# A change to a kernel

A Trainium2 kernel in raw Bass. Each change is traced through the code before it is run; then its result is given, and at the end why.

## The inputs

The reference program's inputs, by name, type and shape:

~~~text
x: float32 [8, 256, 1024]
ctx_4096: float32 [8, 256, 1024]
L0_xattn_conv_w: float32 [1, 2, 7]
L0_xattn_bn_gamma: float32 [1]
L0_xattn_bn_beta: float32 [1]
L0_ffn_A: float32 [8, 16, 1024]
L0_ffn_B: float32 [8, 1024, 16]
L0_ffn_Wr: float32 [8, 1024]
L0_ffn_br: float32 [8]
L1_ffn_W_base: float32 [1024, 1024]
L1_ffn_b_base: float32 [1024]
L1_ffn_W_router: float32 [8, 1024]
L1_ffn_A_stack: float32 [8, 16, 1024]
L1_ffn_B_stack: float32 [8, 1024, 16]
~~~

## The kernel

This version passes the check below. Parts that the changes do not touch are left out, as marked.

~~~python
from contextlib import ExitStack
import concourse.bass as bass
from concourse import mybir
ALU = mybir.AluOpType
ACT = mybir.ActivationFunctionType
AX_X = mybir.AxisListType.X
F32 = mybir.dt.float32
F16 = mybir.dt.float16
BF16 = mybir.dt.bfloat16
U8 = mybir.dt.uint8
P = 128
B = 8
C = 256
D = 1024
CH = C // P
DC = D // P
NT = B * CH
HALF = 512
TOP = 154
TAPS = 7
H = 8
R = 16
HR = H * R
WA = HR + H
EPS_LN = 1e-5
EPS_BN = 1e-5
WS = 64.0
LORA = 2.0
KS = 1.0 / 256.0
WINDOW = 8
AIM = 149.6
QUANTILE, DENSITY = 0.213, 0.39
NEAR_ENOUGH = 13.0
FOLDS = 4
LINKS_A_ROUND = 70
TAKEN = -3.4028234663852886e38
def rounds(eng, n):
    yield 0
    if n > 1:
        with eng.Fori(1, n) as i:
            yield i
def after(tile):
    pair, slot = tile
    return (pair, 1) if slot == 0 else (pair + 1, 0)
def count(tile):
    return tile[0] + 1
def build_kernel(nc, x, ctx_in, conv_w, bn_gamma, bn_beta, A0, B0, Wr0, br0, W_base, b_base, Wr1, A1, B1, out):
    stack = ExitStack()
    with stack:
        def sb(name, shape, dt=F32, scope=stack):
            return scope.enter_context(nc.sbuf_tensor(name, shape, dt))
        def ps(name, shape, scope, dt=F32):
            return scope.enter_context(nc.psum_tensor(name, shape, dt))
        def sem(name):
            return stack.enter_context(nc.semaphore(name))
        def sems(name, n=2):
            return [sem(f"{name}{i}") for i in range(n)]
        base_hi = sb("base_hi", [P, DC, D], F16)
        base_lo = sb("base_lo", [P, DC, D], F16)
# ... lines 60 to 78 left out
def phase_channels(nc, sb, ps, sem, sems, env):
    x, ctx_in, W_base = env["x"], env["ctx_in"], env["W_base"]
    ident, ones, minus_half = env["ident"], env["ones"], env["minus_half"]
    mask, mean_x, rstd_x, coef, dcoef = (env[k] for k in ("mask", "mean_x", "rstd_x", "coef", "dcoef"))
    const_ready, small_in = env["const_ready"], env["small_in"]
    scope = ExitStack()
    with scope:
# ... lines 86 to 161 left out
        def into_down(i, c0, c1):
            d = {"hi": down_hi[i], "lo": down_lo[i]}
            return lambda part, half: d[part][:, 4 * half:4 * half + 4, c0:c1]
        def into_up(i):
            d = {"hi": up_hi[i], "lo": up_lo[i]}
            return lambda part, half: d[part][:, half * HALF:(half + 1) * HALF].rearrange("p (c n) -> p c n", c=4)
        items = []
        for i, (a, w, bm) in enumerate(((env["A0"], env["Wr0"], env["B0"]), (env["A1"], env["Wr1"], env["B1"]))):
# ... lines 170 to 173 left out
        for n, item in enumerate(items):
            per_slot[n % 2] += 16 * (DC if item[4] == "up" else 1)
            arrived.append(per_slot[n % 2])
        def steps(eng, step, links=None):
            for b in (0, 1):
                step(0, b, b, True, True)
            if links is not None:
                entry = links["base"] + links["n"]
            with eng.Fori(1, B // 2 - 1) as g:
                if links is not None:
                    links["base"], links["n"] = entry + (g - 1) * LINKS_A_ROUND, 0
                for j in range(2):
                    step(g, j, 2, True, True)
            if links is not None:
                assert links["n"] == LINKS_A_ROUND, links["n"]
                links["base"], links["n"] = entry + (B // 2 - 2) * LINKS_A_ROUND, 0
            step(B // 2 - 1, 0, 2, True, True)
            step(B // 2 - 1, 1, 2, True, False)
            step(B // 2, 0, 2, False, False)
            step(B // 2, 1, 2, False, False)
        def before(g, j):
            return (g, 0) if j == 1 else (g - 1, 1)
        def next_to(g, j):
            return (g, 1) if j == 0 else (g + 1, 0)
        block = scope.enter_context(nc.Block())
        @block.sync
        def _(sp):
            sp.dma_start(taps[:, :], env["conv_w"].rearrange("a c t -> (a c t)").partition_broadcast(P)).then_inc(taps_in, 16)
            sp.dma_start(env["br_bc"][:, :], env["br0"].partition_broadcast(P)).then_inc(small_in, 16)
            sp.dma_start(env["bias_bc"][:, :], env["b_base"].partition_broadcast(P)).then_inc(small_in, 16)
            sp.dma_start(bn[:, 0:1], env["bn_gamma"].partition_broadcast(P)).then_inc(small_in, 16)
            sp.dma_start(bn[:, 1:2], env["bn_beta"].partition_broadcast(P)).then_inc(small_in, 16)
            def load_weights(n):
                src, rows, _, _, kind = items[n]
                s = n % 2
                sp.wait_ge(w_turned[s], n // 2)
                if kind == "up":
                    for c in range(DC):
                        sp.dma_start(w_in[s][:, c * P:(c + 1) * P].rearrange("p (h r) -> p h r", h=H),
                                     src[:, c]).then_inc(w_loaded[s], 16)
                else:
                    sp.dma_start(w_in[s][0:rows, :], src).then_inc(w_loaded[s], 16)
            def load(b, j, first=False):
                for h in range(CH):
                    if not first:
                        sp.wait_ge(c_turned, 4 * b - 4)
                    sp.dma_start(c_in[j][h][:, :], ctx_in[b, h * P:(h + 1) * P, :]).then_inc(c_loaded[j][h], 16)
                for h in range(CH):
                    if not first:
                        sp.wait_ge(x_normed, CH * b - CH)
                    sp.dma_start(x_in[j][h][:, :], x[b, h * P:(h + 1) * P, :]).then_inc(x_loaded[j][h], 16)
            for n in range(2):
                load_weights(n)
            load(1, 1, True)
            load_weights(2)
            load(2, 0)
            for n in range(3, len(items)):
                load_weights(n)
            load(3, 1)
            with sp.Fori(2, B // 2) as g:
                for j in range(2):
                    load(2 * g + j, j)
        @block.scalar
        def _(act):
# ... lines 238 to 248 left out
            def count(g, j, i, behind=2, here=False):
# ... lines 250 to 253 left out
                last.then_inc(counted[j], 1)
                if behind < 2 and here and 4 * j + i < len(items):
                    hi_parts(4 * j + i)
            def copy_keys(b, j):
                for n in range(4):
                    act.wait_ge(c_turned, 4 * b + n + 1)
                    act.activation(keys[j][:, 2 * n:2 * n + 2, :],
                                   c_ps[:, (n % 2) * HALF:(n % 2 + 1) * HALF].rearrange("p (u c) -> p u c", u=2),
                                   ACT.Copy, scale=KS).then_inc(keys_copied, 1)
            def copy_x(b, j, groups):
                for n in groups:
                    act.wait_ge(x_turned, 4 * b + n + 1)
                    act.activation(xt[j][:, 2 * n:2 * n + 2, :],
                                   x_ps[:, (n % 2) * HALF:(n % 2 + 1) * HALF].rearrange("p (u c) -> p u c", u=2),
                                   ACT.Copy).then_inc(xt_copied, 1)
            def step(g, j, behind, here, ahead):
                b = 2 * g + j
                old = behind >= 1 and (here or j == 0)
                if here:
                    act.wait_ge(keys_copied, 4 * b + 4)
                    count(g, j, 0, behind, here)
                if old:
                    count(*before(g, j), 4)
                if here:
                    count(g, j, 1, behind, here)
                    if behind >= 2:
                        act.wait_ge(split, b - 1)
                    copy_x(b, j, (0, 1, 2))
                    count(g, j, 2, behind, here)
                    copy_x(b, j, (3,))
                if here:
                    count(g, j, 3, behind, here)
                if old:
                    act.wait_ge(proven, b)
                    act.dma_start(mask[:, b - 1, :, :], taken[:, :, :]).then_inc(mask_stored, 16)
                if ahead:
                    copy_keys(b + 1, (j + 1) % 2)
                if not here and j == 1:
                    for u in range(DC):
                        act.wait_ge(crucial_done, DC * (B - 1) + u + 1)
                        last = act.activation(compared[0][:, u, :], cruc[:, u, :], ACT.Copy,
                                              accum_out=maps[:, 0, 1, B - 1, 1 + u:2 + u])
                    last.then_inc(last_summed, 1)
# ... lines 297 to 303 left out
        def _(pool):
# ... lines 305 to 318 left out
            def square(g, j):
                for h in range(CH):
                    wait_alone(pool, const_ready, (c_loaded[j][h], 16 * g + 16), (moments, 2 * g + j))
                    pool.tensor_tensor(c_sq[h][:, :], c_in[j][h][:, :], c_in[j][h][:, :], ALU.mult).then_inc(squared, 1)
            def root(b, j):
                wait_alone(pool, const_ready, (spread, b + 1))
                pool.tensor_tensor(sd[j][:, :], v1[j][:, :], half_power[:, :], ALU.pow).then_inc(rooted, 1)
# ... lines 326 to 335 left out
            def normalise(b, j):
                wait_alone(pool, const_ready, (x_shift, 3 * b + 3), (x_turned, 4 * b), (x_summed, b))
                for h in range(CH):
                    pool.tensor_scalar(xn[h][:, :], x_in[j][h][:, :], rs[:, h:h + 1], shift[:, h:h + 1], ALU.mult,
                                       ALU.add).then_inc(x_normed, 1)
            def gather(b):
                wait_alone(pool, const_ready, (split, b + 1))
                pool.tensor_copy(maps[:, 0, 0, b, 1:1 + DC], largest[:, 0, :]).then_inc(mapped, 1)
                pool.tensor_copy(maps[:, 1, 0, b, 1:1 + DC], largest[:, 1, :]).then_inc(mapped, 1)
                if isinstance(b, int) and b == B - 1:
                    return
                width = C // 2
                for n in range(FOLDS - 1):
# ... lines 349 to 354 left out
            def step(g, j, behind, here, ahead):
                b = 2 * g + j
                if ahead:
                    square(*next_to(g, j))
                    scale_and_shift(b + 1)
                if behind >= 2:
                    gather(b - 2)
                if ahead:
                    normalise(b + 1, (j + 1) % 2)
                    root(b + 1, (j + 1) % 2)
# ... lines 365 to 373 left out
        def _(pe):
# ... lines 375 to 384 left out
            def turn(b, n, dst, src, turned, copied, first=False):
                if not (first and n < 2):
                    pe.wait_ge(copied, 4 * b + n - 1)
                for u in range(2):
# ... lines 389 to 392 left out
            def turn_x(b, groups, first=False):
                pe.wait_ge(x_normed, CH * b + CH)
                for n in groups:
                    turn(b, n, x_ps, xn, x_turned, xt_copied, first)
            def turn_keys(g, j, groups, first=False):
                for h in range(CH):
                    pe.wait_ge(c_loaded[j][h], 16 * g + 16)
                for n in groups:
                    turn(2 * g + j, n, c_ps, c_in[j], c_turned, keys_copied, first)
# ... lines 402 to 413 left out
            def sum_x(b, chunks):
                for c in chunks:
                    for h in range(CH):
                        last = pe.matmul(sum_ps[:, bass.ds(DC * b + c, 1)], xn[h][:, c * P:(c + 1) * P], ones[:, 0:1],
                                         start=(h == 0), stop=(h == CH - 1))
                if DC - 1 in chunks:
                    last.then_inc(x_summed, 1)
            def step(g, j, behind, here, ahead):
                b = 2 * g + j
                weights = range(4 * b, min(4 * b + 4, len(items))) if behind < 2 else ()
                for n in weights[0:1]:
                    turn_weights(n)
                if here:
                    turn_x(b, (0, 1), behind == 0)
                for n in weights[1:2]:
                    turn_weights(n)
                if ahead:
                    sum_keys(b + 1, (j + 1) % 2, behind == 0)
                if here:
                    sum_x(b, range(DC // 2))
                    turn_x(b, (2, 3))
                    sum_x(b, range(DC // 2, DC))
                for n in weights[2:3]:
                    turn_weights(n)
                if ahead:
                    turn_keys(*next_to(g, j), (0, 1))
                for n in weights[3:4]:
                    turn_weights(n)
                if behind >= 1 and (here or j == 0):
                    pe.wait_ge(proof, b)
                    pe.matmul(any_ps[:, :], ones[:, :], n_wrong[:, :], start=True, stop=True).then_inc(proved, 1)
                if ahead:
                    turn_keys(*next_to(g, j), (2, 3))
# ... lines 447 to 464 left out
        def _(dve):
            dve.wait_ge(taps_in, 16)
            dve.wait_ge(const_ready, 16)
            LEAD = 2 * TAPS
            for ch in range(2):
                for t in range(TAPS):
                    w = taps[:, ch * TAPS + t:ch * TAPS + t + 1]
                    if t == 0:
                        ins = dve.tensor_scalar(band[ch][:, :], wide[:, 0:384], w, None, ALU.mult)
                    else:
                        ins = dve.scalar_tensor_tensor(band[ch][:, :], wide[:, t:t + 384], w, band[ch][:, :],
                                                       ALU.mult, ALU.add)
                    ins.then_inc(chain, 1)
                    dve.wait_ge(chain, ch * TAPS + t + 1)
            def lo_parts(n):
                _, _, cols, dest, _ = items[n]
                dve.wait_ge(w_hi, n + 1)
                for half in range(2):
                    src = w_ps[:, half * HALF:(half + 1) * HALF].rearrange("p (c n) -> p c n", c=4)[:, :, 0:cols]
                    last = dve.scalar_tensor_tensor(dest("lo", half), src, WS, dest("hi", half), ALU.mult, ALU.subtract)
                last.then_inc(w_split, 1)
# ... lines 486 to 488 left out
            def link(ins, between=None):
                links["n"] += 1
                own = links["base"] + links["n"]
                ins.then_inc(chain, 1)
                if between is not None:
                    next(between, None)
                wait_alone(dve, const_ready, (chain, own))
# ... lines 496 to 502 left out
            def first_aim_end(b, j):
                dve.wait_ge(rooted, b + 1)
                dve.tensor_scalar(gain[j][:, :], sd[j][:, :], -1.0 / (C * DENSITY), None, ALU.mult)
                dve.scalar_tensor_tensor(lower[j][:, :], sd[j][:, :], QUANTILE, m1[j][:, :], ALU.mult,
                                         ALU.subtract).then_inc(aimed[j], 1)
            def steer_by(g, j, i, between=None):
# ... lines 509 to 522 left out
                for _ in between or ():
                    pass
            def level_of(g, j):
                dve.wait_ge(counted[j], 5 * g + 5)
                dve.tensor_scalar(rank[:, :], signs[j][:, :], -0.5, TOP - C / 2.0, ALU.mult, ALU.add)
                link(dve.tensor_scalar(level[:, :], lower[j][:, :], -1.0, None, ALU.mult))
            def put_away(j):
                for u in range(DC):
                    last = dve.scalar_tensor_tensor(shut[u][:, :], keys[j][:, u, :], level[:, u:u + 1],
                                                    keys[j][:, u, :], ALU.is_ge, ALU.subtract, reverse1=True)
                link(last)
            def nearest():
                for u in range(DC):
                    dve.max(near[:, u, :], shut[u][:, :])
                    yield
            def crucial(j):
                for u in range(DC):
                    dve.tensor_tensor_reduce(out=cruc[:, u, :], in0=taken[:, u, :], in1=xt[j][:, u, :], scale=1.0,
                                             scalar=TAKEN, op0=ALU.mult, op1=ALU.max,
                                             accum_out=largest[:, 0, u:u + 1]).then_inc(crucial_done, 1)
                    yield
# ... lines 544 to 551 left out
            def end_key(b):
                link(dve.tensor_tensor(pick[:, :, :], order[:, :, :].broadcast_to([P, DC, 8]),
                                       rank[:, :].unsqueeze(2).broadcast_to([P, DC, 8]), ALU.is_equal))
                link(dve.tensor_tensor(pick[:, :, :], pick[:, :, :], near[:, :, :], ALU.mult))
                link(dve.tensor_reduce(last_key[:, :], pick[:, :, :], AX_X, ALU.add))
                dve.wait_ge(mask_stored, 16 * b)
# ... lines 558 to 564 left out
            def prove():
                dve.tensor_scalar(wrong[:, :], reached[:, :], float(TOP), None, ALU.not_equal, ALU.add,
                                  accum_out=n_wrong[:, :]).then_inc(proof, 1)
# ... lines 568 to 604 left out
            def step(g, j, behind, here, ahead):
                b = 2 * g + j
                prev = before(g, j)
                old = behind >= 1 and (here or j == 0)
                if behind >= 2:
                    wait_alone(dve, const_ready, (xt_copied, 4 * b - 4), (mapped, 3 * b - 5))
                if old:
                    steer_by(*prev, 3, crucial(j) if behind >= 2 else None)
                elif behind >= 2:
                    for _ in crucial(j):
                        pass
                weights = range(4 * b, min(4 * b + 3, len(items))) if behind < 2 else ()
                if behind == 1 and 4 * b - 1 < len(items):
                    lo_parts(4 * b - 1)
                if ahead:
                    x_statistics(*next_to(g, j))
                if here:
                    steer_by(g, j, 0, subcrucial(j, DC * (b - 2)) if behind >= 2 else None)
                    for n in weights[0:1]:
                        lo_parts(n)
                elif behind >= 2:
                    for _ in subcrucial(j, DC * (b - 2)):
                        pass
                if old:
                    level_of(*prev)
                    put_away(prev[1])
                if here:
                    steer_by(g, j, 1, nearest() if old else None)
                    for n in weights[1:2]:
                        lo_parts(n)
                elif old:
                    for _ in nearest():
                        pass
                if old:
                    end_key(b - 1)
                    for _ in reach(prev[1], range(DC // 2)):
                        pass
                if here:
                    steer_by(g, j, 2)
                    for n in weights[2:3]:
                        lo_parts(n)
                if old:
                    for _ in reach(prev[1], range(DC // 2, DC)):
                        pass
                if old:
                    prove()
                if ahead:
                    first_aim(b + 1, (j + 1) % 2)
                if old:
                    settle(b - 1, prev[1])
                if ahead:
                    first_aim_end(b + 1, (j + 1) % 2)
# ... lines 657 to 661 left out
            def then(ins):
                t["n"] += 1
                ins.then_inc(tail, 1)
                dve.wait_ge(tail, t["n"])
# ... lines 666 to 677 left out
            N = float(B * D)
# ... lines 679 to 694 left out
            then(dve.tensor_tensor(dcoef[:, :], coef[:, 0, :], coef[:, 1, :], ALU.subtract))
def since(eng, *waits):
    for s, v in waits:
        if not (isinstance(v, int) and v <= 0):
            eng.wait_ge(s, v)
def wait_alone(eng, settled, *waits):
    waits = [(s, v if isinstance(v, int) else eng.to_reg(v)) for s, v in waits]
    eng.wait_ge(settled, 1)
    since(eng, *waits)
def product(pe, acc, pairs, first=True, final=True):
    for n, (w, m) in enumerate(pairs):
        last = pe.matmul(acc, w, m, start=(first and n == 0), stop=(final and n == len(pairs) - 1))
    return last
class Norm:
    def __init__(self, name, sb, sem, scope, resid, ident, minus_half, settled, turned_ps, slots):
# ... lines 710 to 721 left out
    def vector_stats(self, dve, t, updated=None):
        if updated is not None:
            wait_alone(dve, self.settled, updated)
        for k in range(2):
            last = dve.bn_stats(self.stats[:, k, :], self.resid[:, t, k * HALF:(k + 1) * HALF])
        last.then_inc(self.part_stats, 1)
        wait_alone(dve, self.settled, (self.part_stats, t + 1))
        dve.bn_aggr(self.mv[:, :], self.stats[:, :, :]).then_inc(self.stats_ready, 1)
    def pool_rstd(self, pool, t):
        wait_alone(pool, self.settled, (self.stats_ready, t + 1), (self.normed, t))
        pool.tensor_scalar(self.ve[:, :], self.mv[:, 1:2], EPS_LN, None, ALU.add).then_inc(self.eps_added, 1)
        pool.wait_ge(self.eps_added, t + 1)
        pool.tensor_tensor(self.rstd[:, :], self.ve[:, :], self.minus_half[:, 0:1], ALU.pow).then_inc(self.rstd_ready, 1)
    def vector_norm(self, dve, t):
        since(dve, (self.stats_ready, t + 1), (self.rstd_ready, t + 1), (self.turned, t))
        dve.tensor_scalar(self.xn[:, :], self.resid[:, t, :], self.mv[:, 0:1], self.rstd[:, :],
                          ALU.subtract, ALU.mult).then_inc(self.normed, 1)
    def tensor_turn(self, pe, t, *area_free):
        since(pe, (self.normed, t + 1), *area_free)
        for c in range(DC):
            last = pe.transpose(self.turned_ps[:, c * P:(c + 1) * P], self.xn[:, c * P:(c + 1) * P], self.ident[:, :])
        last.then_inc(self.turned, 1)
    def scalar_hi(self, act, t, s, used):
        since(act, (self.turned, t + 1), used)
        act.activation(self.hi[s][:, :], self.turned_ps[:, :], ACT.Copy).then_inc(self.hi_ready, 1)
    def vector_lo(self, dve, t, s):
        dve.wait_ge(self.hi_ready, t + 1)
        dve.tensor_tensor(self.lo[s][:, :], self.turned_ps[:, :], self.hi[s][:, :], ALU.subtract).then_inc(self.lo_ready, 1)
    def pairs(self, s, hi, lo, chunks=range(DC)):
        out = []
        for c in chunks:
            x_hi, x_lo = self.hi[s][:, c * P:(c + 1) * P], self.lo[s][:, c * P:(c + 1) * P]
            out += [(x_hi, hi(c)), (x_hi, lo(c)), (x_lo, hi(c))]
        return out
def upto(v):
    return min(v, NT) if isinstance(v, int) else v
def phase_stream(nc, sb, ps, sem, sems, env):
    resid, ident, ctx_in, W_base = (env[k] for k in ("resid", "ident", "ctx_in", "W_base"))
    base_hi, base_lo, bias_bc = env["base_hi"], env["base_lo"], env["bias_bc"]
    down_hi, down_lo, up_hi, up_lo = (env[k] for k in ("down_hi", "down_lo", "up_hi", "up_lo"))
# ... lines 762 to 765 left out
    with scope:
# ... lines 767 to 769 left out
        q_small = ps("q_small", [P, HALF], scope)
        bank = [ps(f"bank{i}", [P, HALF], scope) for i in range(3)]
        F0, L0, L1, F1, Q0, Q1 = (bank[i % 3] for i in range(6))
        def norm(name, slots):
            return Norm(name, sb, sem, scope, resid, ident, env["minus_half"], settled, turned_ps, slots)
        gate = sb("gate", [P, DC, P], F32, scope)
        prod = sb("prod", [P, D], F32, scope)
        x_loaded = sems("r_x_loaded")
        gate_ready, gate_turned, multiplied, x_added = (
            sem(n) for n in ("gate_ready", "gate_turned", "multiplied", "x_added"))
        nl, nq, nf = norm("nl", 1), norm("nq", 1), norm("nf", 2)
        l_logit, l_e, l_score = (sb(f"l_{n}", [P, H], F32, scope) for n in ("logit", "e", "score"))
        f_e, f_m8, f_rest, f_kept, f_comb = (sb(f"f_{n}", [P, H], F32, scope) for n in ("e", "m8", "rest", "kept", "comb"))
        l_nmax, l_tot, l_inv, q_nmax, q_tot, q_inv, f_nmax, f_den, f_inv = (
            sb(n, [P, 1], F32, scope) for n in ("l_nmax", "l_tot", "l_inv", "q_nmax", "q_tot", "q_inv",
                                                "f_nmax", "f_den", "f_inv"))
        l_low, f_low = (sb(n, [P, HR], F32, scope) for n in ("l_low", "f_low"))
        l_low_hi, l_low_lo, f_low_hi, f_low_lo = (
            sb(n, [P, HR], F16, scope) for n in ("l_low_hi", "l_low_lo", "f_low_hi", "f_low_lo"))
        q_e = sb("q_e", [P, C], F32, scope)
        e_hi, e_lo = (sb(n, [P, C], F16, scope) for n in ("e_hi", "e_lo"))
        c_in = [sb(f"q_c_in{h}", [P, D], F32, scope) for h in range(CH)]
        part = sb("ctx_parts", [P, 4, CH * D], F16, scope)
        v_hi, v_lo = (part[:, k, :].rearrange("p (h d) -> p h d", h=CH) for k in (0, 1))
        k_hi, k_lo = (part[:, k, :].rearrange("p (c n) -> p c n", c=DC) for k in (2, 3))
        c_loaded = sems("q_c_loaded")
        k_turned, k_hi_ready, k_lo_ready, v_hi_ready, v_lo_ready = (
            sem(f"{n}") for n in ("k_turned", "k_hi_ready", "k_lo_ready", "v_hi_ready", "v_lo_ready"))
        l_projected, l_max, l_exp, l_scaled, l_turned, l_hi, l_lo = (
            sem(f"l_{n}") for n in ("projected", "max", "exp", "scaled", "turned", "hi", "lo"))
        f_projected, f_max, f_exp, f_scaled, f_turned, f_hi, f_lo, f_biased, f_stored = (
            sem(f"f_{n}") for n in ("projected", "max", "exp", "scaled", "turned", "hi", "lo", "biased", "stored"))
        q_scored, q_max, q_exp, q_inverse, q_turned, q_hi, q_lo = (
            sem(f"q_{n}") for n in ("scored", "max", "exp", "inverse", "turned", "hi", "lo"))
        l_full, l_added, q_full, q_added, f_full, f_added = (
            sem(n) for n in ("l_full", "l_added", "q_full", "q_added", "f_full", "f_added"))
        l_chain, f_chain = sem("l_chain"), sem("f_chain")
        L_LINKS, F_LINKS = 3, 9
        def steps(eng, step):
            for n in range(4):
                step(n // 2, n % 2, n)
            with eng.Fori(2, NT // 2 - 2) as g:
                for s in range(2):
                    step(g, s, 2 * g + s)
            for n in range(NT - 4, NT + 3):
                step(n // 2, n % 2, n)
        def of_three_on(g, s, n):
            return n + 3, g + 1 + s, 1 - s
        def there(t):
            return not isinstance(t, int) or 0 <= t < NT
        b_in = [sb(f"b_in{s}", [P, D], F32, scope) for s in range(2)]
        b_ps = (F0, f_small)
        b_loaded = sems("b_loaded")
        b_turned, b_hi, b_lo = (sem(f"b_{n}") for n in ("turned", "hi", "lo"))
        def base_block(n, place):
            return range(3 * n + place, min(3 * n + place + 1, DC)) if isinstance(n, int) else ()
        def base_part(part, o, half):
            return part[:, 4 * half:4 * half + 4, o * P:(o + 1) * P]
        block = scope.enter_context(nc.Block())
        @block.sync
        def _(sp):
            def load_x(t, batch, half):
                sp.wait_ge(x_loaded[half], 16 * batch)
                sp.dma_start(resid[:, t, :], x[batch, half * P:(half + 1) * P, :]).then_inc(x_loaded[half], 16)
            def step(g, s, n):
                if there(n + 4):
                    load_x(n + 4, g + 2, s)
                for place in range(3):
                    for o in base_block(n, place):
                        sp.wait_ge(b_turned, o - 1 if o > 1 else 0)
                        sp.dma_start(b_in[o % 2][:, :], W_base[o * P:(o + 1) * P, :]).then_inc(b_loaded[o % 2], 16)
                if s == 1 and there(n + 1):
                    for h in range(CH):
                        since(sp, (k_turned, 2 * g + h + 1), (v_hi_ready, 2 * g + h + 1), (v_lo_ready, 2 * g + h + 1))
                        sp.dma_start(c_in[h][:, :], ctx_in[g + 1, h * P:(h + 1) * P, :]).then_inc(c_loaded[h], 16)
                if there(n - 3):
                    sp.wait_ge(f_added, 2 * (n - 3) + 2)
                    sp.dma_start(out[n - 3], resid[:, n - 3, :]).then_inc(f_stored, 16)
            for t in range(4):
                load_x(t, t // 2, t % 2)
            for h in range(CH):
                sp.dma_start(c_in[h][:, :], ctx_in[0, h * P:(h + 1) * P, :]).then_inc(c_loaded[h], 16)
            steps(sp, step)
            sp.wait_ge(f_stored, 16 * NT)
        @block.gpsimd
        def _(pool):
            def step(g, s, n):
                if there(n - 2):
                    nf.pool_rstd(pool, n - 2)
                if s == 1 and there(n):
                    for h in range(CH):
                        wait_alone(pool, settled, (v_hi_ready, 2 * g + h + 1))
                        pool.tensor_tensor(v_lo[:, h, :], c_in[h][:, :], v_hi[:, h, :], ALU.subtract).then_inc(v_lo_ready, 1)
                if there(n - 2):
                    wait_alone(pool, settled, (nf.normed, n - 1))
                    r = resid[:, n - 2, :]
                    pool.tensor_tensor(r, r, bias_bc[:, :], ALU.add).then_inc(f_biased, 1)
                if there(n):
                    nq.pool_rstd(pool, n)
                if there(n + 2):
                    nl.pool_rstd(pool, n + 2)
            nl.pool_rstd(pool, 0)
            nl.pool_rstd(pool, 1)
            steps(pool, step)
        @block.tensor
        def _(pe):
            def project(nx, s, i, small, free, done, t):
                since(pe, (nx.lo_ready, t + 1), free)
                product(pe, small[:, 0:WA], nx.pairs(s, lambda c: down_hi[i][:, c, :], lambda c: down_lo[i][:, c, :])
                        ).then_inc(done, 1)
            def rise(i, acc, cols, low_hi, low_lo, first):
                return product(pe, acc[:, :], [(low_hi[:, :], up_hi[i][:, cols]), (low_hi[:, :], up_lo[i][:, cols]),
                                               (low_lo[:, :], up_hi[i][:, cols])], first)
            def base(s, acc, cols, chunks):
                product(pe, acc[:, :], nf.pairs(s, lambda c: base_hi[:, c, cols], lambda c: base_lo[:, c, cols], chunks),
                        0 in chunks, False)
            def turn_keys(g, h, *free):
                since(pe, (c_loaded[h], 16 * g + 16), *free)
                for c in range(DC):
                    last = pe.transpose(turned_ps[:, c * P:(c + 1) * P], c_in[h][:, c * P:(c + 1) * P], ident[:, :])
                last.then_inc(k_turned, 1)
            def turn_gate(t, *free):
                since(pe, (gate_ready, t + 1), *free)
                for c in range(DC):
                    last = pe.transpose(turned_ps[:, c * P:(c + 1) * P], gate[:, c, :], ident[:, :])
                last.then_inc(gate_turned, 1)
            def turn_base(o):
                pe.wait_ge(b_loaded[o % 2], 16 * (o // 2) + 16)
                pe.wait_ge(b_lo, o)
                for c in range(DC):
                    last = pe.transpose(b_ps[c // 4][:, (c % 4) * P:(c % 4 + 1) * P], b_in[o % 2][:, c * P:(c + 1) * P],
                                        ident[:, :])
                last.then_inc(b_turned, 1)
            def step(g, s, n):
                m, k, fs = n - 1, n - 3, (s + 1) % 2
                L, Q, F = there(n), there(m), there(k)
                left, right = slice(0, HALF), slice(HALF, D)
                if F and isinstance(k, int) and k == 0:
                    pe.wait_ge(b_lo, DC)
                if F:
                    project(nf, fs, 1, f_small, (f_lo, k), f_projected, k)
                if L:
                    project(nl, 0, 0, l_small, (l_lo, n), l_projected, n)
                if there(n + 1):
                    nl.tensor_turn(pe, n + 1, (nq.lo_ready, n))
                for o in base_block(n, 0):
                    turn_base(o)
                if F:
                    since(pe, (f_added, 2 * k))
                    base(fs, F0, left, range(DC))
                if there(n + 3):
                    turn_gate(n + 3, (nl.lo_ready, n + 2))
                if F:
                    pe.wait_ge(f_scaled, k + 1)
                    pe.transpose(f_small[:, 256:256 + P], f_low[:, :], ident[:, :]).then_inc(f_turned, 1)
                if L:
                    pe.wait_ge(l_scaled, n + 1)
                    pe.transpose(l_small[:, 256:256 + P], l_low[:, :], ident[:, :]).then_inc(l_turned, 1)
                if Q:
                    since(pe, (nq.lo_ready, m + 1), (k_lo_ready, 2 * (g if s else g - 1) + 2), (q_lo, m))
                    product(pe, q_small[:, 0:C], nq.pairs(0, lambda c: k_hi[:, c, :], lambda c: k_lo[:, c, :])
                            ).then_inc(q_scored, 1)
                for o in base_block(n, 1):
                    turn_base(o)
                if F:
                    pe.wait_ge(f_lo, k + 1)
                    rise(1, F0, left, f_low_hi, f_low_lo, False).then_inc(f_full, 1)
                if L:
                    since(pe, (l_lo, n + 1), (q_added, 2 * (n - 2) + 1))
                    rise(0, L0, left, l_low_hi, l_low_lo, True).then_inc(l_full, 1)
                    since(pe, (q_added, 2 * (n - 2) + 2))
                    rise(0, L1, right, l_low_hi, l_low_lo, True).then_inc(l_full, 1)
                if there(n - 2):
                    nf.tensor_turn(pe, n - 2, (multiplied, upto(n + 4)), (nl.lo_ready, upto(n + 2)), (nq.lo_ready, upto(n)))
                if F:
                    pe.wait_ge(f_added, 2 * k + 1)
                    base(fs, F1, right, range(DC // 2))
                if Q:
                    pe.wait_ge(q_exp, m + 1)
                    for j in range(CH):
                        last = pe.transpose(q_small[:, C + j * P:C + (j + 1) * P], q_e[:, j * P:(j + 1) * P], ident[:, :])
                    last.then_inc(q_turned, 1)
                if s == 0 and there(n):
                    turn_keys(g, 0, (nf.lo_ready, n - 1), (multiplied, upto(n + 4)), (nl.lo_ready, upto(n + 2)))
                if F:
                    base(fs, F1, right, range(DC // 2, DC))
                    rise(1, F1, right, f_low_hi, f_low_lo, False).then_inc(f_full, 1)
                if s == 0 and there(n):
                    turn_keys(g, 1, (k_lo_ready, 2 * g + 1))
                for o in base_block(n, 2):
                    turn_base(o)
                if Q:
                    since(pe, (q_lo, m + 1), (v_lo_ready, 2 * (g if s else g - 1) + 2))
                    for i, (acc, cols) in enumerate(((Q0, left), (Q1, right))):
                        since(pe, (l_added, 2 * n + i + 1 if L else 0), (q_added, 2 * m - 1 + i))
                        pairs = []
                        for j in range(CH):
                            h, l = e_hi[:, j * P:(j + 1) * P], e_lo[:, j * P:(j + 1) * P]
                            pairs += [(h, v_hi[:, j, cols]), (h, v_lo[:, j, cols]), (l, v_hi[:, j, cols])]
                        product(pe, acc[:, :], pairs).then_inc(q_full, 1)
                if there(n):
                    nq.tensor_turn(pe, n, *([(k_lo_ready, 2 * g + 2)] if s == 0 else
                                            [(nf.lo_ready, n - 1), (multiplied, upto(n + 4)),
                                             (nl.lo_ready, upto(n + 2))]))
            turn_gate(0)
            turn_gate(1, (multiplied, 1))
            nl.tensor_turn(pe, 0, (multiplied, 2))
            turn_gate(2, (nl.lo_ready, 1))
            steps(pe, step)
        @block.scalar
        def _(act):
            def keys(g, h):
                since(act, (k_turned, 2 * g + h + 1), (q_scored, 2 * g))
                act.activation(k_hi[:, :, h * P:(h + 1) * P], turned_ps[:, :].rearrange("p (c n) -> p c n", c=DC),
                               ACT.Copy).then_inc(k_hi_ready, 1)
            def gates(t, batch, half):
                since(act, (gate_turned, t))
                for c in range(DC):
                    n = batch * DC + c
                    last = act.activation(gate[:, c, :], mask[:, batch, c, half * P:(half + 1) * P], ACT.Identity,
                                          bias=coef[:, 1, bass.ds(n, 1)], scale=dcoef[:, bass.ds(n, 1)])
                last.then_inc(gate_ready, 1)
            def base_hi_part(o):
                act.wait_ge(b_turned, o + 1)
                for half in range(2):
                    last = act.activation(base_part(base_hi, o, half), b_ps[half][:, :].rearrange("p (c n) -> p c n", c=4),
                                          ACT.Copy, scale=WS)
                last.then_inc(b_hi, 1)
            def step(g, s, n):
                m, k, fs = n - 1, n - 3, (s + 1) % 2
                L, Q, F = there(n), there(m), there(k)
                if s == 1 and L:
                    for h in range(CH):
                        since(act, (c_loaded[h], 16 * g + 16), (q_full, 4 * g))
                        act.activation(v_hi[:, h, :], c_in[h][:, :], ACT.Copy).then_inc(v_hi_ready, 1)
                if F:
                    act.wait_ge(f_max, k + 1)
                    act.activation(f_e[:, :], f_small[:, HR:WA], ACT.Exp, bias=f_nmax[:, :],
                                   scale=1.0 / WS).then_inc(f_exp, 1)
                if L:
                    act.wait_ge(l_max, n + 1)
                    act.activation(l_e[:, :], l_logit[:, :], ACT.Exp, bias=l_nmax[:, :],
                                   accum_out=l_tot[:, :]).then_inc(l_exp, 1)
                if there(n + 1):
                    nl.scalar_hi(act, n + 1, 0, (l_projected, n + 1))
                for o in base_block(n, 0):
                    base_hi_part(o)
                if F:
                    since(act, (f_turned, k + 1), (f_full, 2 * k))
                    act.activation(f_low_hi[:, :], f_small[:, 256:256 + P], ACT.Copy).then_inc(f_hi, 1)
                if L:
                    since(act, (l_turned, n + 1), (l_full, 2 * n))
                    act.activation(l_low_hi[:, :], l_small[:, 256:256 + P], ACT.Copy).then_inc(l_hi, 1)
                if Q:
                    since(act, (q_max, m + 1), (q_turned, m))
                    act.activation(q_e[:, :], q_small[:, 0:C], ACT.Exp, bias=q_nmax[:, :],
                                   accum_out=q_tot[:, :]).then_inc(q_exp, 1)
                for o in base_block(n, 1):
                    base_hi_part(o)
                if there(n - 2):
                    nf.scalar_hi(act, n - 2, s, (f_full, 2 * (n - 4) + 2))
                if there(n + 4):
                    gates(n + 4, g + 2, s)
                if Q:
                    since(act, (q_turned, m + 1), (q_full, 2 * m))
                    act.activation(e_hi[:, :], q_small[:, C:2 * C], ACT.Copy).then_inc(q_hi, 1)
                if s == 0 and L:
                    keys(g, 0)
                if s == 0 and L:
                    keys(g, 1)
                if L:
                    nq.scalar_hi(act, n, 0, (q_scored, n))
                for o in base_block(n, 2):
                    base_hi_part(o)
            for t in range(4):
                if t == 3:
                    nl.scalar_hi(act, 0, 0, (l_projected, 0))
                gates(t, t // 2, t % 2)
            steps(act, step)
        @block.vector
        def _(dve):
            def add(t, half, acc, scale, full, added):
                dve.wait_ge(full, 2 * t + half + 1)
                r = resid[:, t, half * HALF:(half + 1) * HALF]
                dve.scalar_tensor_tensor(r, acc[:, :], scale, r, ALU.mult, ALU.add).then_inc(added, 1)
            def gates(n, k, L, F):
                link = {"L": 0, "F": 0}
                def f_link(ins):
                    link["F"] += 1
                    ins.then_inc(f_chain, 1)
                def f_linked():
                    wait_alone(dve, settled, (f_chain, F_LINKS * k + link["F"]))
                def l_link(ins):
                    link["L"] += 1
                    ins.then_inc(l_chain, 1)
                def l_linked():
                    dve.wait_ge(l_chain, L_LINKS * n + link["L"])
                if F:
                    dve.wait_ge(f_projected, k + 1)
                    f_link(dve.tensor_reduce(f_nmax[:, :], f_small[:, HR:WA], AX_X, ALU.max, negate=True))
                if L:
                    dve.wait_ge(l_projected, n + 1)
                    l_link(dve.scalar_tensor_tensor(l_logit[:, :], l_small[:, HR:WA], 1.0 / WS, env["br_bc"][:, :],
                                                    ALU.mult, ALU.add))
                if F:
                    f_linked()
                    dve.tensor_scalar(f_nmax[:, :], f_nmax[:, :], 1.0 / WS, None, ALU.mult).then_inc(f_max, 1)
                if L:
                    l_linked()
                    dve.tensor_reduce(l_nmax[:, :], l_logit[:, :], AX_X, ALU.max, negate=True).then_inc(l_max, 1)
                if F:
                    wait_alone(dve, settled, (f_exp, k + 1))
                    f_link(dve.max(f_m8[:, :], f_e[:, :]))
                if L:
                    dve.wait_ge(l_exp, n + 1)
                    l_link(dve.reciprocal(l_inv[:, :], l_tot[:, :]))
                if F:
                    f_linked()
                    f_link(dve.tensor_tensor(f_den[:, :], f_m8[:, 0:1], f_m8[:, 1:2], ALU.add))
                if L:
                    l_linked()
                    l_link(dve.tensor_scalar(l_score[:, :], l_e[:, :], l_inv[:, :], LORA * H / WS, ALU.mult, ALU.mult))
                if F:
                    f_linked()
                    f_link(dve.memset(f_m8[:, 2:H], -5.0))
                if L:
                    l_linked()
                    dve.tensor_tensor(l_low[:, :].rearrange("p (h r) -> p h r", h=H),
                                      l_small[:, 0:HR].rearrange("p (h r) -> p h r", h=H),
                                      l_score[:, :].unsqueeze(2).broadcast_to([P, H, R]), ALU.mult).then_inc(l_scaled, 1)
                if F:
                    f_linked()
                    f_link(dve.match_replace(f_rest[:, :], f_m8[:, :], f_e[:, :], -1.0))
                    f_link(dve.reciprocal(f_inv[:, :], f_den[:, :]))
                    f_linked()
                    f_link(dve.tensor_tensor(f_kept[:, :], f_rest[:, :], f_e[:, :], ALU.not_equal))
                    f_linked()
                    f_link(dve.tensor_tensor(f_kept[:, :], f_kept[:, :], f_e[:, :], ALU.mult))
                    f_linked()
                    f_link(dve.tensor_scalar(f_comb[:, :], f_kept[:, :], f_inv[:, :], LORA / WS, ALU.mult, ALU.mult))
                    f_linked()
                    assert link["F"] == F_LINKS, link
                    dve.tensor_tensor(f_low[:, :].rearrange("p (h r) -> p h r", h=H),
                                      f_small[:, 0:HR].rearrange("p (h r) -> p h r", h=H),
                                      f_comb[:, :].unsqueeze(2).broadcast_to([P, H, R]), ALU.mult).then_inc(f_scaled, 1)
            def low_part(small, hi, lo, hi_ready, lo_ready, t):
                dve.wait_ge(hi_ready, t + 1)
                dve.tensor_tensor(lo[:, :], small, hi[:, :], ALU.subtract).then_inc(lo_ready, 1)
            def keys(g, h):
                dve.wait_ge(k_hi_ready, 2 * g + h + 1)
                dve.tensor_tensor(k_lo[:, :, h * P:(h + 1) * P], turned_ps[:, :].rearrange("p (c n) -> p c n", c=DC),
                                  k_hi[:, :, h * P:(h + 1) * P], ALU.subtract).then_inc(k_lo_ready, 1)
            def multiply(t, batch, half):
                since(dve, (gate_turned, t + 1), (x_added, t))
                dve.wait_ge(x_loaded[half], 16 * batch + 16)
                dve.scalar_tensor_tensor(prod[:, :], resid[:, t, :], mean_x[:, bass.ds(t, 1)], turned_ps[:, :],
                                         ALU.subtract, ALU.mult).then_inc(multiplied, 1)
            def add_gated(t):
                dve.wait_ge(multiplied, t + 1)
                dve.scalar_tensor_tensor(resid[:, t, :], prod[:, :], rstd_x[:, bass.ds(t, 1)], resid[:, t, :],
                                         ALU.mult, ALU.add).then_inc(x_added, 1)
            def base_lo_part(o):
                dve.wait_ge(b_hi, o + 1)
                for half in range(2):
                    last = dve.scalar_tensor_tensor(base_part(base_lo, o, half),
                                                    b_ps[half][:, :].rearrange("p (c n) -> p c n", c=4), WS,
                                                    base_part(base_hi, o, half), ALU.mult, ALU.subtract)
                last.then_inc(b_lo, 1)
            def step(g, s, n):
                m, k, fs = n - 1, n - 3, (s + 1) % 2
                L, Q, F = there(n), there(m), there(k)
                if there(n - 2):
                    dve.wait_ge(q_inverse, n - 1)
                    for half, acc in ((0, Q0), (1, Q1)):
                        add(n - 2, half, acc, q_inv[:, :], q_full, q_added)
                if there(n - 1):
                    nq.vector_lo(dve, n - 1, 0)
                gates(n, k, L, F)
                if there(n + 1):
                    nl.vector_lo(dve, n + 1, 0)
                for o in base_block(n, 0):
                    base_lo_part(o)
                if there(n - 2):
                    nf.vector_stats(dve, n - 2, (q_added, 2 * (n - 2) + 2))
                if there(n + 3):
                    multiply(*of_three_on(g, s, n))
                if F:
                    low_part(f_small[:, 256:256 + P], f_low_hi, f_low_lo, f_hi, f_lo, k)
                if L:
                    low_part(l_small[:, 256:256 + P], l_low_hi, l_low_lo, l_hi, l_lo, n)
                if there(n - 2):
                    nf.vector_norm(dve, n - 2)
                if Q:
                    dve.wait_ge(q_scored, m + 1)
                    dve.tensor_reduce(q_nmax[:, :], q_small[:, 0:C], AX_X, ALU.max, negate=True).then_inc(q_max, 1)
                for o in base_block(n, 1):
                    base_lo_part(o)
                if F:
                    dve.wait_ge(f_biased, k + 1)
                    add(k, 0, F0, 1.0 / WS, f_full, f_added)
                if L:
                    for half, acc in ((0, L0), (1, L1)):
                        add(n, half, acc, 1.0 / WS, l_full, l_added)
                if there(n + 3):
                    add_gated(n + 3)
                if there(n - 2):
                    nf.vector_lo(dve, n - 2, s)
                if Q:
                    dve.wait_ge(q_exp, m + 1)
                    dve.reciprocal(q_inv[:, :], q_tot[:, :]).then_inc(q_inverse, 1)
                if L:
                    nq.vector_stats(dve, n, (l_added, 2 * n + 2))
                if Q:
                    low_part(q_small[:, C:2 * C], e_hi, e_lo, q_hi, q_lo, m)
                if s == 0 and L:
                    keys(g, 0)
                if there(n + 2):
                    nl.vector_stats(dve, n + 2, (x_added, n + 3))
                if L:
                    nq.vector_norm(dve, n)
                if s == 0 and L:
                    keys(g, 1)
                if there(n + 2):
                    nl.vector_norm(dve, n + 2)
                if F:
                    add(k, 1, F1, 1.0 / WS, f_full, f_added)
                for o in base_block(n, 2):
                    base_lo_part(o)
            multiply(0, 0, 0)
            add_gated(0)
            nl.vector_stats(dve, 0, (x_added, 1))
            multiply(1, 0, 1)
            nl.vector_norm(dve, 0)
            add_gated(1)
            nl.vector_lo(dve, 0, 0)
            nl.vector_stats(dve, 1, (x_added, 2))
            multiply(2, 1, 0)
            nl.vector_norm(dve, 1)
            add_gated(2)
            steps(dve, step)
_INS = ["x", "ctx_4096", "L0_xattn_conv_w", "L0_xattn_bn_gamma", "L0_xattn_bn_beta", "L0_ffn_A", "L0_ffn_B",
        "L0_ffn_Wr", "L0_ffn_br", "L1_ffn_W_base", "L1_ffn_b_base", "L1_ffn_W_router", "L1_ffn_A_stack",
        "L1_ffn_B_stack"]
def kernel(**inputs):
    import numpy as _np
    import concourse.bacc as _bacc
    from concourse import mybir as _mybir
    from concourse.bass_utils import run_bass_kernel_spmd as _run
    nc = _bacc.Bacc("TRN2", target_bir_lowering=False, num_devices=1)
    arrays, args = {}, []
    for name in _INS:
        a = _np.ascontiguousarray(inputs[name])
        arrays[f"in_{name}_dram"] = a
        args.append(nc.dram_tensor(f"in_{name}_dram", a.shape, _mybir.dt.from_np(a.dtype), kind="ExternalInput").ap())
    out = nc.dram_tensor("out_0_dram", (B, C, D), F32, kind="ExternalOutput").ap()
    build_kernel(nc, *args, out)
    r = _run(nc, [arrays], core_ids=[0])
    return r.results[0]["out_0_dram"]
~~~

## The check

Each version is built for the chip and then run in the instruction-level simulator with its race detector on. The run must end, and the outputs must be finite and agree with the reference within bounds. A version can fail by a data race, a semaphore race, a deadlock, NaN or inf, wrong values, a read of memory that it has not written, or a refusal by the build. The simulator fills memory that was never written with NaN and refuses most reads of bytes that still belong to an earlier tile.

## Change 1, to the kernel above

~~~diff
--- before.py
+++ after.py
@@ -822,22 +822,25 @@
         b_loaded = sems("b_loaded")
         b_turned, b_hi, b_lo = (sem(f"b_{n}") for n in ("turned", "hi", "lo"))
         def base_block(n, place):
-            return range(3 * n + place, min(3 * n + place + 1, DC)) if isinstance(n, int) else ()
+            o = 2 * n + 2 + place
+            return (o,) if isinstance(o, int) and o < DC else ()
         def base_part(part, o, half):
             return part[:, 4 * half:4 * half + 4, o * P:(o + 1) * P]
         block = scope.enter_context(nc.Block())
         @block.sync
         def _(sp):
+            def load_base(o):
+                since(sp, (b_turned, o - 1))
+                sp.dma_start(b_in[o % 2][:, :], W_base[o * P:(o + 1) * P, :]).then_inc(b_loaded[o % 2], 16)
             def load_x(t, batch, half):
                 sp.wait_ge(x_loaded[half], 16 * batch)
                 sp.dma_start(resid[:, t, :], x[batch, half * P:(half + 1) * P, :]).then_inc(x_loaded[half], 16)
             def step(g, s, n):
                 if there(n + 4):
                     load_x(n + 4, g + 2, s)
-                for place in range(3):
+                for place in range(2):
                     for o in base_block(n, place):
-                        sp.wait_ge(b_turned, o - 1 if o > 1 else 0)
-                        sp.dma_start(b_in[o % 2][:, :], W_base[o * P:(o + 1) * P, :]).then_inc(b_loaded[o % 2], 16)
+                        load_base(o)
                 if s == 1 and there(n + 1):
                     for h in range(CH):
                         since(sp, (k_turned, 2 * g + h + 1), (v_hi_ready, 2 * g + h + 1), (v_lo_ready, 2 * g + h + 1))
@@ -845,8 +848,11 @@
                 if there(n - 3):
                     sp.wait_ge(f_added, 2 * (n - 3) + 2)
                     sp.dma_start(out[n - 3], resid[:, n - 3, :]).then_inc(f_stored, 16)
-            for t in range(4):
-                load_x(t, t // 2, t % 2)
+            for t in range(2):
+                load_x(t, 0, t)
+                load_base(t)
+            for t in range(2, 4):
+                load_x(t, 1, t - 2)
             for h in range(CH):
                 sp.dma_start(c_in[h][:, :], ctx_in[0, h * P:(h + 1) * P, :]).then_inc(c_loaded[h], 16)
             steps(sp, step)
@@ -956,8 +962,6 @@
                     rise(1, F1, right, f_low_hi, f_low_lo, False).then_inc(f_full, 1)
                 if s == 0 and there(n):
                     turn_keys(g, 1, (k_lo_ready, 2 * g + 1))
-                for o in base_block(n, 2):
-                    turn_base(o)
                 if Q:
                     since(pe, (q_lo, m + 1), (v_lo_ready, 2 * (g if s else g - 1) + 2))
                     for i, (acc, cols) in enumerate(((Q0, left), (Q1, right))):
@@ -972,8 +976,10 @@
                                             [(nf.lo_ready, n - 1), (multiplied, upto(n + 4)),
                                              (nl.lo_ready, upto(n + 2))]))
             turn_gate(0)
+            turn_base(0)
             turn_gate(1, (multiplied, 1))
             nl.tensor_turn(pe, 0, (multiplied, 2))
+            turn_base(1)
             turn_gate(2, (nl.lo_ready, 1))
             steps(pe, step)
         @block.scalar
@@ -1039,12 +1045,13 @@
                     keys(g, 1)
                 if L:
                     nq.scalar_hi(act, n, 0, (q_scored, n))
-                for o in base_block(n, 2):
-                    base_hi_part(o)
             for t in range(4):
                 if t == 3:
                     nl.scalar_hi(act, 0, 0, (l_projected, 0))
+                    base_hi_part(1)
                 gates(t, t // 2, t % 2)
+                if t == 0:
+                    base_hi_part(0)
             steps(act, step)
         @block.vector
         def _(dve):
@@ -1193,15 +1200,15 @@
                     nl.vector_norm(dve, n + 2)
                 if F:
                     add(k, 1, F1, 1.0 / WS, f_full, f_added)
-                for o in base_block(n, 2):
-                    base_lo_part(o)
             multiply(0, 0, 0)
             add_gated(0)
             nl.vector_stats(dve, 0, (x_added, 1))
+            base_lo_part(0)
             multiply(1, 0, 1)
             nl.vector_norm(dve, 0)
             add_gated(1)
             nl.vector_lo(dve, 0, 0)
+            base_lo_part(1)
             nl.vector_stats(dve, 1, (x_added, 2))
             multiply(2, 1, 0)
             nl.vector_norm(dve, 1)
~~~

### Trace

1. The hunks in order.
 - `base_block(n, place)`: from `3n+place` to `o = 2n+2+place`, filter `o < DC` (DC = 8). Touches every W_base block.
 - Sync: new `load_base(o)` with `since(sp, (b_turned, o - 1))`; places 0 and 1 only.
 - Sync preamble: x0, base0, x1, base1, x2, x3. Touches `b_in`, `b_loaded`.
 - Tensor: place 2 removed; `turn_base(0)` after `turn_gate(0)`, `turn_base(1)` after `nl.tensor_turn(pe, 0)`. Touches `b_ps = (F0, f_small)`.
 - Scalar: place 2 removed; `base_hi_part(0)` after gates(0), `base_hi_part(1)` before gates(3).
 - Vector: place 2 removed; `base_lo_part(0)` after vector_stats 0, `base_lo_part(1)` after vector_lo 0.

2. Coverage of `base_block`. n=0: o=2,3. n=1: 4,5. n=2: 6,7. n=3: 8,9, filtered out. Inside the Fori, n is `2 * g + s`, with g a loop value, so o is not an int and the result is `()`. The last Python trips n = 12..18 (NT = 16) give o ≥ 26. The preamble gives 0 and 1. All eight blocks appear once and in ascending order on each engine. Does any place 2 call remain? Sync uses range(2), the other three lost theirs. Closed.

3. `load_base` waits. o=0: value -1, skipped. o=1: 0, skipped. o=2: b_turned ≥ 1, so `b_in[0]` has been read by turn_base(0). o=3: ≥ 2. o=7: ≥ 6. Each overwrites `b_in[o%2]` only after block o-2 was turned. `turn_base(o)` waits `b_loaded[o%2]` at `16*(o//2)+16`: o=0: 16; o=1: 16 on the other semaphore; o=2: 32; o=7: 64. Two DMAs in flight on one b_loaded? Load 2 is issued after b_turned ≥ 1, which follows the wait for load 0's full 16. Closed.

4. `load_x` order on sync. Waits for t=0,1 are x_loaded[half] ≥ 0; for t=2,3 `16 * batch` = 16. `load_x(t, 0, t)` gives half t; `load_x(t, 1, t - 2)` gives batch 1, half 0 and 1. The old `t // 2, t % 2` gives the same. The waits need only earlier DMAs. Then c_in.

5. PSUM banks. `F0, L0, L1, F1, Q0, Q1 = bank[i % 3]`: F0 = bank0, L0 = bank1, L1 = bank2, F1 = bank0, Q0 = bank1, Q1 = bank2. So b_ps is bank0 and f_small. Who uses bank0 or f_small otherwise? Only F work, k = n-3 ≥ 0, so from n=3. Is any base block turned at n=3? None; the last is 7 at n=2. PE waits `b_lo, DC` = 8 when k == 0 before project. b_lo reaches 8 after eight base_lo_part calls. The declaration of f_small is in left-out lines 767 to 769; whether it shares a bank with l_small or turned_ps cannot be seen. The earlier code already turned block 0 into it while L work ran, in `step` n=0. In the preamble other PSUM traffic is turned_ps only.

6. If f_small shared a bank with turned_ps there would be a conflict: `turned_ps` holds [P, D] fp32 = 4096 B, two banks; q_small, bank×3 are four; f_small and l_small use columns up to 256+128 = 384 fp32 = 1536 B each, one bank each. Total 2+4+2 = 8 banks of 8, so each has its own bank. The 16 KiB per partition is exactly filled, with no growth. Closed as far as the printed widths show.

7. b_ps reuse. PE turn_base(1) waits `b_lo ≥ 1`, and block 0's Scalar reads precede b_lo since base_lo_part(0) waits `b_hi ≥ 1`. turn_base(0) waits b_lo ≥ 0. Scalar reads bank0 and then f_small; DVE reads after b_hi. Scalar's `last.then_inc(b_hi, 1)` covers both halves since ACT is strict FIFO per the Trainium skill's PSUM page. Could ACT and DVE collide? DVE starts at b_hi ≥ o+1, ACT next reads after b_turned ≥ o+2, which follows b_lo ≥ o+1. Serial. The first PE write into these banks in this phase: the earlier phase's PSUM scope ended with its Block; the earlier version also made PE write turned_ps at once in `turn_gate(0)`. Bank0 was first written at n=0 after waits. Does any earlier-phase access reach past its block? All engines' bodies leave through the Block; Tensor's turn_base(0) additionally follows gate_ready ≥ 1 and a DMA issued in this block. Closed.

8. Deadlock trace of the preamble.
 - ACT: gates(0): since(gate_turned, 0) passes; gate_ready=1. base_hi_part(0): b_turned ≥ 1.
 - PE: turn_gate(0) → gate_turned=1; turn_base(0): b_loaded[0] ≥ 16 → b_turned=1. Then turn_gate(1, multiplied 1) needs gate_ready ≥ 2.
 - ACT: b_hi=1, gates(1): gate_turned ≥ 1 → gate_ready=2. gates(2): gate_turned ≥ 2.
 - DVE: multiply(0): gate_turned ≥ 1, x_loaded → multiplied=1. add_gated(0) → x_added=1. stats 0. base_lo_part(0): b_hi ≥ 1 → b_lo=1. multiply(1): gate_turned ≥ 2.
 - PE: turn_gate(1) → gate_turned=2. nl.tensor_turn(0): normed ≥ 1, multiplied ≥ 2.
 - DVE: multiply(1) → 2; vector_norm(0): rstd_ready ≥ 1 from Pool, whose pool_rstd(0) needs stats_ready 1, given. normed=1. add_gated(1). vector_lo(0): hi_ready ≥ 1.
 - PE: turned=1; turn_base(1): b_loaded[1] ≥ 16, b_lo ≥ 1 → b_turned=2; turn_gate(2) needs gate_ready ≥ 3, nl.lo_ready ≥ 1.

9. Continuing.
 - ACT: gates(2) after gate_turned 2 → gate_ready=3. t=3: scalar_hi(0) needs turned 1 → hi_ready=1. base_hi_part(1): b_turned ≥ 2 → b_hi=2. gates(3): gate_turned ≥ 3.
 - DVE: vector_lo(0) → lo_ready=1. base_lo_part(1): b_hi ≥ 2 → b_lo=2. stats 1, multiply(2): gate_turned ≥ 3.
 - PE: turn_gate(2) → 3. ACT gates(3) → gate_ready 4.
 No cycle. Pool pool_rstd(1) waits stats_ready 2 and normed 1, both given.

10. Steps n=0. PE order: project(nl,0), nl.tensor_turn(1), turn_base(2), turn_gate(3). turn_base(2) waits b_loaded[0] ≥ 32, b_lo ≥ 2. Sync at n=0: load_x(4), batch 2 half 0, waits x_loaded[0] ≥ 32 from x0 and x2, given; load_base(2) b_turned ≥ 1; load_base(3) b_turned ≥ 2, given by the preamble. ACT: l_exp, scalar_hi(1), base_hi_part(2); DVE: gates, vector_lo(1), base_lo_part(2), multiply(3). Place 0 keeps its old position, so relative order holds. Place 1, o=3: PE after the Q part, ACT after q_e, DVE after q_nmax; b_lo ≥ 3 is from place 0 in the same step. Closed.

11. Sync blocked elsewhere? At n=1, s=1: load_base(4) b_turned ≥ 3, load_base(5) ≥ 4: both from n=0. c_in reload waits k_turned 2g+h+1 for g=0: turns in n=0 on PE, independent of later sync work. n=2: load_base(6) ≥ 5, load_base(7) ≥ 6, from n=1. x loads for n+4 precede. PE at n=1 needs load 4, whose sync wait uses only n=0 work. No cycle.

12. Race on base_hi/base_lo versus the earlier phase: these are persistent buffers written here only by ACT and DVE; the readers, `base(...)`, run for k ≥ 0 after `b_lo ≥ 8`, and b_lo follows b_hi. DVE's later base_lo_part writes disjoint columns `o*P`. Whether lines 762 to 769 alias `b_in` with something is not visible, but `b_in` is declared from `sb` here. The PE wait for k == 0 exists at Python n=3, where k is an int. Base_hi by ACT is ordered through b_hi→b_lo→PE.

13. DVE reader of b_hi data: base_lo_part reads base_hi after b_hi. Neighbours: in the DVE preamble base_lo_part(0) follows vector_stats 0; it writes unrelated bytes. The bn_aggr result `mv` is read by vector_norm(0), which waits stats_ready ≥ 1. `prod` is read by add_gated after `multiplied`. ACT's `gate` overwrite by gates(1): waits gate_turned ≥ 1. The `b_turned`, `b_hi` and `b_lo` waits use ge with single producers in queue order. DVE's two-input op takes only one PSUM operand, `b_ps`; base_hi is SBUF. Legal.

14. Weighing: every count lines up, all eight blocks are covered and no cycle appears. The riskiest new access is PE's write of block 1 into bank0 and f_small during the preamble, closed by `pe.wait_ge(b_lo, o)`. What remains is the unseen declaration of f_small. The forecast is a pass.

Verdict before the run: it passes the check (chance of passing: 90 in 100).

### Result

The version passed the check.

## Why change 1 passed

A near version read memory that it had not written, or went out of bounds:

~~~text
RuntimeError: Attempt to read data for sbuf tensor base_hi (id: 6) accessed memory that's uninitialized
~~~

From that version to this one (the hunks that bear on the fault; 3 others are left out):

~~~diff
--- before.py
+++ after.py
@@ -823,5 +823,6 @@
         b_turned, b_hi, b_lo = (sem(f"b_{n}") for n in ("turned", "hi", "lo"))
         def base_block(n, place):
-            return range(3 * n + place, min(3 * n + place + 1, DC)) if isinstance(n, int) and n < -5 else ()
+            o = 2 * n + 2 + place
+            return (o,) if isinstance(o, int) and o < DC else ()
         def base_part(part, o, half):
             return part[:, 4 * half:4 * half + 4, o * P:(o + 1) * P]
@@ -846,6 +849,9 @@
                     sp.wait_ge(f_added, 2 * (n - 3) + 2)
                     sp.dma_start(out[n - 3], resid[:, n - 3, :]).then_inc(f_stored, 16)
-            for t in range(4):
-                load_x(t, t // 2, t % 2)
+            for t in range(2):
+                load_x(t, 0, t)
+                load_base(t)
+            for t in range(2, 4):
+                load_x(t, 1, t - 2)
             for h in range(CH):
                 sp.dma_start(c_in[h][:, :], ctx_in[0, h * P:(h + 1) * P, :]).then_inc(c_loaded[h], 16)
@@ -906,5 +912,5 @@
                 left, right = slice(0, HALF), slice(HALF, D)
                 if F and isinstance(k, int) and k == 0:
-                    pass
+                    pe.wait_ge(b_lo, DC)
                 if F:
                     project(nf, fs, 1, f_small, (f_lo, k), f_projected, k)
@@ -973,6 +977,8 @@
                                              (nl.lo_ready, upto(n + 2))]))
             turn_gate(0)
+            turn_base(0)
             turn_gate(1, (multiplied, 1))
             nl.tensor_turn(pe, 0, (multiplied, 2))
+            turn_base(1)
             turn_gate(2, (nl.lo_ready, 1))
             steps(pe, step)
@@ -1040,10 +1046,11 @@
                 if L:
                     nq.scalar_hi(act, n, 0, (q_scored, n))
-                for o in base_block(n, 2):
-                    base_hi_part(o)
             for t in range(4):
                 if t == 3:
                     nl.scalar_hi(act, 0, 0, (l_projected, 0))
+                    base_hi_part(1)
                 gates(t, t // 2, t % 2)
+                if t == 0:
+                    base_hi_part(0)
             steps(act, step)
         @block.vector
@@ -1194,13 +1201,13 @@
                 if F:
                     add(k, 1, F1, 1.0 / WS, f_full, f_added)
-                for o in base_block(n, 2):
-                    base_lo_part(o)
             multiply(0, 0, 0)
             add_gated(0)
             nl.vector_stats(dve, 0, (x_added, 1))
+            base_lo_part(0)
             multiply(1, 0, 1)
             nl.vector_norm(dve, 0)
             add_gated(1)
             nl.vector_lo(dve, 0, 0)
+            base_lo_part(1)
             nl.vector_stats(dve, 1, (x_added, 2))
             multiply(2, 1, 0)
~~~

`base_hi` is read by `base_lo_part`, part by part after `b_hi`, and by `base(...)`, first at n=3, where k is 0. The easiest break is a block that no trip produces. The new `o = 2 * n + 2 + place` gives 2,3 at n=0, 4,5 at n=1 and 6,7 at n=2. The preamble calls give 0 and 1, so all DC = 8 blocks are written once, in the same order on every engine.

`pe.wait_ge(b_lo, DC)` holds the Tensor queue at k == 0. Its eight increments come from `base_lo_part`, each after `b_hi`, so both halves of the split weights are complete.

The near version's `base_block` required `n < -5`, so it always returned `()`. It had no preamble parts, and the wait was replaced by `pass`. Nothing wrote `base_hi`, and the message reports an uninitialized read of it, likely in the first `base(fs, F0, left, range(DC))`. That run shows what the missing writers cost. The wait with writers absent, or the writers without the wait, was not run.

Moving blocks 0 and 1 forward is safe because `pe.wait_ge(b_lo, o)` protects the shared PSUM pair, `since(sp, (b_turned, o - 1))` protects `b_in`, and F work starts at n=3, after block 7. The deciding rule here, that each byte of `base_hi` needs an ordered writer before its read, comes from the code (the order) and the message (the writer).

The trace in hindsight. Step 2's enumeration of the blocks decided it, with the `b_lo ≥ 8` wait in steps 5 and 12.

Step 6 is false in "f_small and l_small use columns up to 256+128 = 384 fp32 = 1536 B each": `turn_base` also writes `f_small` through `b_ps[c // 4]` at columns up to 512, which is 2048 B. That still fills one bank, so its total of 8 banks is unchanged.

Steps 5, 6 and 14 rested on left-out declarations of `f_small`, `l_small` and `turned_ps`. The pass shows no conflict there in the simulator; it settles nothing for the chip.

To carry over. When one-time weight preparation is redistributed between a preamble and loop trips, and the consumer has one wait for all of it, as here, list every block index each engine produces and confirm that this wait equals the full count and precedes the first read.
